# A change to a kernel

A Trainium2 kernel in raw Bass. Each change is traced through the code before it is run; then its result is given, and at the end why.

## The inputs

From the reference program:

~~~python
kernel_name = 'mk_decoder_preln_d1_seqx_r8_20c5a9'
~~~

The reference program's inputs, by name, type and shape:

~~~text
x: float32 [8, 128, 128]
ctx_1024: float32 [8, 128, 128]
L0_attn_Wq: float32 [128, 128]
L0_attn_Wk: float32 [128, 128]
L0_attn_Wv: float32 [128, 128]
L0_attn_Wo: float32 [128, 128]
L0_attn_log_c: float32 []
L0_attn_log_beta: float32 []
L0_xattn_igate_kernel: float32 [384, 4]
L0_xattn_igate_bias: float32 [4]
L0_xattn_fgate_kernel: float32 [384, 4]
L0_xattn_fgate_bias: float32 [4]
L0_xattn_outnorm_scale: float32 [128]
L0_ffn_router_w: float32 [8, 128]
L0_ffn_gate_w: float32 [8, 128, 256]
L0_ffn_gate_b: float32 [8, 256]
L0_ffn_up_w: float32 [8, 128, 256]
L0_ffn_up_b: float32 [8, 256]
L0_ffn_down_w: float32 [8, 256, 128]
L0_ffn_down_b: float32 [8, 128]
~~~

## The kernel

This version passes the check below. Parts that the changes do not touch are left out, as marked.

~~~python
import numpy as np
import concourse.bass as bass
from concourse import mybir
from contextlib import ExitStack
B, S, D = 8, 128, 128
NT = B * S
H, DH = 16, 8
XH, XD = 4, 32
E, F, FC = 8, 256, 2
CB = 4
NCH = B // CB
CT = CB * S
PB = 2
NP = B // PB
PT_ = PB * S
FRONT_AT = 13
HALF = S // 2
NU = 2 * B
UW = 768
SLOTS = 8
LN_EPS, ATT_EPS, HEAD_EPS = 1e-5, 1e-8, 1e-6
FAR = 1e30
C_ID = 0
C_BLK = 128
C_CM = 256
C_NSEL = 320
C_COL = C_NSEL + XH
(K_ONE, K_C, K_G1, K_G2, K_M3, K_M36, K_EPS, K_SEPS, K_R8, K_HALF, K_1, K_HEPS, K_EPSB) = range(13)
C_IOTA = C_COL + 16
C_TOT = C_IOTA + CB * E
B_ID = 0
B_SEL = 128
B_SEL2 = B_SEL + 8
B_MASK = B_SEL2 + 2 * S
B_SLOT = B_MASK + S
B_TOT = B_SLOT + 4
LN_SHIFT = float(np.exp(2 * (0.693 - 0.25)))
def constants():
# ... lines 39 to 60 left out
    c[:, C_IOTA:] = np.tile(np.arange(E), CB)[None, :]
# ... lines 62 to 73 left out
def head_rows():
    p = np.arange(128)
    return (8 * (p // 32 % 2) + 2 * (p % 4) + p // 64) * DH + p // 4 % DH
def stack_rows():
    r = np.zeros((128, 4, PT_), np.float32)
    row = np.arange(128)
    r[(row // DH % SLOTS == 6) & (row % DH >= 3) & (row % DH < 6)] = 1.0
    return r.astype(mybir.dt.np(mybir.dt.bfloat16))
def decoder_layer(nc, x, ctx, ctx_t, wq_t, wk_t, wv_t, wo_t, log_c, log_beta, ig_k, ig_b, fg_k, fg_b,
# ... lines 83 to 86 left out
    ALU, ACT, AX = mybir.AluOpType, mybir.ActivationFunctionType, mybir.AxisListType
    es = ExitStack()
    with es:
        def sb(name, shape, dt=fp32):
            return es.enter_context(nc.sbuf_tensor(name, shape, dt))
        def over(old, shape, dt=fp32, at=0):
            n = int(np.prod(shape[1:]))
            axes = " ".join("abcd"[:len(shape) - 1])
            flat = old[0:shape[0], at:at + n]
            flat = flat if dt == fp32 else flat.bitcast(dt)
            return flat.rearrange(f"p ({axes}) -> p {axes}", **dict(zip("abcd", shape[1:])))
        def sem(name):
            return es.enter_context(nc.semaphore(name))
        q_dram = nc.dram_tensor("q_split", [NP, 4, SLOTS, DH, 4, PT_], bf16, kind="Internal").ap()
        k_dram = nc.dram_tensor("k_split", [NP, SLOTS, 2, 2, DH, 4, PT_], bf16, kind="Internal").ap()
        n_dram = nc.dram_tensor("n_split", [NP, 2, 2, DH, 4, PT_], bf16, kind="Internal").ap()
        cf = sb("cf", [128, C_TOT])
        cb = sb("cb", [128, B_TOT], bf16)
        ident = cf[:, C_ID:C_ID + 128]
# ... lines 106 to 118 left out
        acc = ctx_sb
        ctx1 = sb("ctx1", [128, B, XH, XD + 1])
        wg_raw = sb("wg_raw", [128, 3, 36])
        wg = sb("wg", [128, 2, 36])
# ... lines 123 to 131 left out
        xn = sb("xn", [128, CB, D])
        xT = sb("xT", [128, NT])
        proj_mem = sb("proj_mem", [128, 8 * CT])
        qkf = over(proj_mem, [128, 2, CT])
        qk_sq = over(proj_mem, [128, 2, CT], at=2 * CT)
        wn = over(proj_mem, [128, 2, CT], at=4 * CT)
        r1 = over(proj_mem, [128, 2, CT], at=6 * CT)
        w1_mem = sb("w1_mem", [128, 2 * CT])
        w1 = over(w1_mem, [128, 2, CT])
        wd = over(proj_mem, [128, E * FC, D])
        u0 = sb("u0", [128, 2, CT], bf16)
        u1 = sb("u1", [128, 2, CT], bf16)
        split_mem = sb("split_mem", [128, NCH * SLOTS * CT])
        split = [split_mem[:, n * SLOTS * CT:(n + 1) * SLOTS * CT].bitcast(bf16)
                 .rearrange("p (s n t) -> p s n t", s=2, n=SLOTS) for n in range(NCH)]
        ctxT = over(split_mem, [128, NT], at=2048)
        ksl = sb("ksl", [128, CT], bf16)
        nsl = sb("nsl", [128, NCH, CT], bf16)
        vab = sb("vab", [128, B, 2, 144])
        sk_, sn_ = ([sb(f"{n}{k}", [128, 4, PT_], bf16) for k in range(2)] for n in ("stk", "stn"))
        sq_ = [sb(f"stq{k}", [128, 8 * PB, 2, HALF], bf16) for k in range(2)]
        v_st = [sb(f"v_st{k}", [128, PB, 144]) for k in range(2)]
        dist_mem = sb("dist_mem", [128, 10 * UW])
        e2 = over(dist_mem, [128, 2, UW])
        l1 = over(dist_mem, [128, 2, UW], at=2 * UW)
        sqn = sb("sqn", [128, UW])
        wt = over(dist_mem, [128, 2, UW], at=4 * UW)
        da = over(dist_mem, [128, 2, UW], at=6 * UW)
        prod = over(dist_mem, [128, 2, UW], at=8 * UW)
        lp = sb("lp", [128, UW])
        m_ge = sb("m_ge", [128, 2, UW], u8)
        m_gt = sb("m_gt", [128, 2, UW], u8)
        dist = sb("dist", [128, 4, UW])
        nm = sb("nm", [128, 8])
        nmr = sb("nmr", [128, 2, 8])
        nmp = sb("nmp", [128, 3, 8], bf16)
        shift = sb("shift", [128, 128], bf16)
        pT = sb("pT", [128, 2, UW])
        o_sb = sb("o_sb", [128, H, DH + 1])
        o_rec = sb("o_rec", [128, H])
        o_n = sb("o_n", [128, H, DH])
        oT = sb("oT", [128, 128])
        xblk = [over(split_mem, [128, CB, XH, S]), over(dist_mem, [128, CB, XH, S], at=4 * NT)]
        frow = over(split_mem, [36, 2, CT], at=3072)
        lf = over(proj_mem, [4, CT], at=4 * CT)
        cs = over(proj_mem, [4, CT], at=5 * CT)
        runmax_all = [over(w1_mem, [128, CT], at=c * CT) for c in range(NCH)]
        runmax = [t[0:4, :] for t in runmax_all]
        arow = over(proj_mem, [36, CT], at=7 * CT)
        aT = sb("aT", [128, NCH, CB, 36])
        enm = sb("enm", [128, NCH, CB, XH])
        dT = over(split_mem, [128, 2, XH, S], at=4096)
        cT = over(split_mem, [128, 2, XH, S], at=5120)
        hs = over(dist_mem, [128, CB, XH, XD + 1], at=6 * NT)
        hden = sb("hden", [128, 3, CB * XH])
        hn = over(split_mem, [128, CB * XH, XD], at=6144)
        hc = over(split_mem, [128, CB * XH, XD], at=6656)
        hq = over(split_mem, [128, CB * XH, XD], at=7168)
        hst = sb("hst", [128, 8, CB * XH])
        lg = sb("lg", [128, CB, E])
        top = sb("top", [128, CB, 8])
        topi = sb("topi", [128, CB, 8], u32)
        rt = sb("rt", [128, 5, CB, E])
        rsum = sb("rsum", [128, 4, CB])
        wts = sb("wts", [128, B, E])
        wtsT = sb("wtsT", [E, CT])
        x3T = over(dist_mem, [128, NT])
        xhi = sb("xhi", [128, NT], fp32r)
        xlo = sb("xlo", [128, NT], fp32r)
        whi = sb("whi", [128, 2, 2, F], fp32r)
        wlo = sb("wlo", [128, 2, 2, F], fp32r)
        sil = over(dist_mem, [128, 2, CT], at=3 * NT)
        hT = over(dist_mem, [128, 4, CT], at=4 * NT)
        P1 = es.enter_context(nc.psum_tensor("P1", [128, 2, 512], fp32))
        P2 = es.enter_context(nc.psum_tensor("P2", [128, 2, 512], fp32))
        P3 = es.enter_context(nc.psum_tensor("P3", [128, 2, 512], fp32))
        PO = es.enter_context(nc.psum_tensor("PO", [128, 512], fp32))
        PM = es.enter_context(nc.psum_tensor("PM", [128, 512], fp32))
        names = ("cf_in par_in cb_in wqkv_in misc_in ctx_in exp_in stack0 v0_in v1_in out_done "
                 "bn_done mv_done lnv_done r0_done nt_done xn_done tr_full xT_done "
                 "v_full nrm_full qkf_done sq_done v_done wn_done split_b split_c split_done low_done "
                 "par_a coef_done init_done chain_a chain_d chain_p "
                 "d2_full n1_full e2_done l1_done sqn_done wt_done lp_done ds_done pT_done shift_done oT_done "
                 "ge_done da_done sel_done prod_done dist_done nm_done o_copied o_done x1_done "
                 "gt_done causal_done nmT_full t_full pv_done oT_full wo_full "
                 "g_full abs_done l1p_done a_done rT_full aT_done enm_done ex_full dT_done cT_done "
                 "hs_done hq_done hr_done "
                 "lg_full lg_done re_done rexp_done wts_done wT_full wT_done bias_full acc_done xhl_done "
                 "w_ready whi_done gu_full sil_done h_done y_full y_done qk_full par_ln o_rec_done nm0_done nm1_done nm2_done nm3_done "
                 "qk2_full hh_full hc_done hvar_done xhi_done wg_done xblk0 passed blk_done zeroed").split()
        sm = {n: sem(n) for n in names}
# ... lines 223 to 226 left out
        class At:
            def __init__(self, i, k):
                self.i, self.k = i, k
            def __add__(self, d):
                return At(self.i, self.k + d)
            def __sub__(self, d):
                return At(self.i, self.k - d)
            def there(self):
                return self.i is not None or 0 <= self.k < NU
            def n(self, more=0):
                v = self.k + more
                if self.i is None:
                    return v if v > 0 else None
                assert v > 0, "a wait on a register stays above zero"
                return self.i * 4 + v
            def batch(self, more=0):
                v = 2 * (self.k // 4) + (self.k % 2) + more
                if self.i is None:
                    return v
                assert v > 0, "a wait on a register stays above zero"
                return self.i * 2 + v
            def ends_batch(self):
                return self.k % 4 >= 2 and self.there()
        def wait(eng, name, n):
            if n is None or (isinstance(n, int) and n <= 0):
                return
            eng.wait_ge(sm[name], n)
        def pass_waits(eng):
            eng.sem_inc(sm["passed"], 1)
        def steps(eng, step, first, last, lo, hi, front):
            for s in range(first, lo):
                step(At(None, s))
            with eng.Fori(0, (hi - lo + 1) // 4) as i:
                for j in range(4):
                    step(At(i, lo + j))
            for s in range(hi + 1, NU + 5):
                if s <= last:
                    step(At(None, s))
                if 0 <= s - FRONT_AT < 5:
                    front(0, s - FRONT_AT)
# ... lines 267 to 296 left out
        def linker(eng, name):
            count = [0]
            def link(ins):
                count[0] += 1
                ins.then_inc(sm[name], 1)
                eng.wait_ge(sm[name], count[0])
            return link
        NO = {(k, c): 2 * k + c for k in range(3) for c in range(NCH)}
        def chunk(t, c):
            return t[:, c * CB:(c + 1) * CB, :]
        def tok(t, c, b=None):
            return t[:, c * CT:(c + 1) * CT] if b is None else t[:, c * CT + b * S:c * CT + (b + 1) * S]
        def wide(t, *shape):
            return t.broadcast_to(list(shape))
        def load_stack(sp, bp, k):
            n = bass.ds(bp, 1)
            for j in range(2):
                r = slice(j * HALF, (j + 1) * HALF)
                q = q_dram[n, 2 * j + k].rearrange("a s d g (m t) -> (a s d) (g m) t", t=HALF)
                sp.dma_start(sq_[k][r, :, j, :], q).then_inc(stack_in[k], 16)
                sp.dma_start(sk_[k][r, :, :], k_dram[n, :, j, k].rearrange("a s d g t -> (a s) d (g t)")).then_inc(stack_in[k], 16)
                last = slice(j * HALF + HALF - DH, (j + 1) * HALF)
                sp.dma_start(sn_[k][last, :, :], n_dram[n, j, k].rearrange("a d g t -> (a d) (g t)")).then_inc(stack_in[k], 16)
        def load_values(sp, bp, k):
            sp.dma_start(v_st[k][:, :, :], vab[:, bass.ds(bp * PB, PB), k, :]).then_inc(sm[f"v{k}_in"], 16)
        def cross_bank(m):
            return (PO, PM)[m % 2] if m < CB else P1[:, m % 2, :]
        def back_banks(c):
            return (PM[:, :], PO[:, :]) if c == 0 else (P3[:, 0, :], P3[:, 1, :])
        @block.sync
        def _(sp):
# ... lines 328 to 380 left out
            def next_stack(bp, k):
                sp.wait_ge(sm["d2_full"], bp * 4 + (2 * k - 2))
                sp.wait_ge(sm["n1_full"], bp * 4 + (2 * k - 2))
                load_stack(sp, bp, k)
            def next_values(bp, k):
                sp.wait_ge(sm["pv_done"], bp * 4 + (2 * k - 2))
                load_values(sp, bp, k)
            for k in range(2):
# ... lines 389 to 401 left out
        def _(pool):
# ... lines 403 to 444 left out
            def zeros(s):
                if s == 5:
                    for n in range(NP):
                        pool.wait_ge(stored[n], 96)
                    pool.memset(arow[:, :], 0.0)
                    pool.memset(w1_mem[:, :], 0.0)
                    pool.memset(xblk[0][:, :, :, :], 0.0).then_inc(sm["xblk0"], 1)
# ... lines 452 to 460 left out
            pool.wait_ge(sm["ctx_in"], 32)
            pool.tensor_copy(ctx1[:, :, :, 0:XD], ctx_sb[:, :, :].rearrange("p b (h d) -> p b h d", h=XH)).then_inc(sm["par_a"], 1)
            pool.wait_ge(sm["exp_in"], 48)
            def prepare(z, e, slot):
                w = wgu[:, bass.ds(e, 1), :, :].rearrange("p a g f -> p (a g f)")
                hi = whi[:, slot].rearrange("p g f -> p (g f)")
                lo = wlo[:, slot].rearrange("p g f -> p (g f)")
                if not isinstance(z, int) or z >= 2:
                    pool.wait_ge(sm["gu_full"], z * 2 - 2)
                pool.tensor_copy(hi, w).then_inc(sm["whi_done"], 1)
                pool.wait_ge(sm["whi_done"], z + 1)
                pass_waits(pool)
                pool.tensor_tensor(lo, w, hi, ALU.subtract).then_inc(sm["w_ready"], 1)
# ... lines 474 to 482 left out
        def _(act):
            link = linker(act, "chain_a")
            A = act.activation
            act.preload_act_table_set("natural_log_exp_and_others")
            def parameters():
                act.wait_ge(sm["cf_in"], 16)
                act.wait_ge(sm["par_in"], 32)
                link(A(par_w[:, 0, :], par[:, :], ACT.Abs))
                link(A(par_w[:, 1, :], par_w[:, 0, :], ACT.Exp, scale=-1.0))
                A(par_w[:, 2, :], par_w[:, 1, :], ACT.Ln, bias=col(K_1)).then_inc(sm["par_ln"], 1)
            def rstd_start(n, var, eps, done, before, store):
                act.wait_ge(sm[before], n)
                link(A(store[0], var, ACT.Ln, bias=eps))
                A(store[1], store[0], ACT.Exp, scale=-0.5).then_inc(sm[done], 1)
            def norm_rstd(n):
                wait(act, "xn_done", CB * (n - 1))
                rstd_start(CB * (n + 1), mv[:, n % 2, :, 1], eps_col[:, :], "r0_done", "mv_done",
                           (rs[:, n % 2, 0, :], rs[:, n % 2, 1, :]))
            def evacuate_xT(n, src, dst):
                act.wait_ge(sm["tr_full"], n + 1)
                A(dst, src, ACT.Copy).then_inc(sm["xT_done"], 1)
            act.wait_ge(sm["init_done"], 1)
            norm_rstd(NO[0, 0])
            parameters()
            evacuate_xT(NO[0, 0], PM[:, :], tok(xT, 0))
            norm_rstd(NO[0, 1])
            for c in range(NCH):
                wait(act, "split_b", 2 * c)
                wait(act, "nrm_full", 2 * c)
                for s in range(2):
                    act.wait_ge(sm["qk_full"], 2 * c + s + 1)
                    sign = 1.0 if s == 0 else -2.0
                    A(split[c][:, s, 0:3, :] if s == 0 else split[c][:, s, 1:6:2, :],
                      P1[:, s, :].unsqueeze(1).broadcast_to([128, 3, CT]), ACT.Copy, scale=sign)
                    A(qkf[:, s, :], P1[:, s, :], ACT.Copy, scale=sign).then_inc(sm["qkf_done"], 1)
                    A(qk_sq[:, s, :], P1[:, s, :], ACT.Square).then_inc(sm["sq_done"], 1)
                if c == 0:
                    evacuate_xT(NO[0, 1], PM[:, :], tok(xT, 1))
                act.wait_ge(sm["v_full"], c + 1)
                act.wait_ge(sm["init_done"], 2)
                for k in range(2):
                    va = vab[:, c * CB:(c + 1) * CB, k, 0:72].rearrange("p b (h n) -> p b h n", n=DH + 1)
                    A(va[:, :, :, 0:DH], P3[:, 0, :].rearrange("p (b k h n) -> p b k h n", b=CB, k=2, h=8)[:, :, k, :, :],
                      ACT.Copy)
                    for i in range(2):
                        vb = vab[:, c * CB:(c + 1) * CB, k, 72 + 36 * i:108 + 36 * i].rearrange(
                            "p b (j q n) -> p b j q n", j=2, q=2)
                        lo = P3[0:HALF, 0, :].rearrange("p (b m q j n) -> p b m q j n", b=CB, m=4, q=2, j=2)
                        hi = P3[HALF:128, 1, 0:256].rearrange("p (b m j n) -> p b m j n", b=CB, m=4, j=2)
                        A(vb[0:HALF, :, :, 0, 0:DH], lo[:, :, 2 * k + i, 0, :, :], ACT.Copy)
                        last = A(vb[HALF:128, :, :, 1, 0:DH], hi[:, :, 2 * k + i, :, :], ACT.Copy)
                last.then_inc(sm["v_done"], 1)
                act.wait_ge(sm["coef_done"], 1)
                wait(act, "split_done", c)
                for s in range(2):
                    act.wait_ge(sm["nrm_full"], 2 * c + s + 1)
                    bias = {} if s == 0 else {"bias": col(K_C)}
                    A(u0[:, s, :], P2[:, s, :], ACT.Identity, scale=coef[:, :], **bias)
                    A(wn[:, s, :], P2[:, s, :], ACT.Identity, scale=coef[:, :], **bias).then_inc(sm["wn_done"], 1)
            def step(s):
                u, t = s + 1, s - 3
                p = u.k % 2
                ps1, ps2 = (P[:, :, 0:384] for P in (P1, P2))
                def row(t, w=None):
                    r = t[:, :] if w is None else t[:, w, :]
                    return r.rearrange("p (i n) -> p i n", i=2)
                if u.there():
                    wait(act, "d2_full", u.n(1))
                    for w in ("l1_done", "ge_done", "prod_done", "gt_done"):
                        wait(act, w, u.n(-1))
                    A(row(e2, p), ps1, ACT.Relu).then_inc(sm["e2_done"], 1)
                x = s - 5
                if x.ends_batch():
                    act.wait_ge(sm["oT_full"], x.batch(1))
                    A(oT[:, :], PM[:, 0:128], ACT.Copy).then_inc(sm["oT_done"], 1)
                if u.there():
                    wait(act, "e2_done", u.n(1))
                    wait(act, "da_done", u.n(-1))
                    A(l1[:, p, :], e2[:, p, :], ACT.Ln, scale=LN_SHIFT, bias=col(K_SEPS)).then_inc(sm["l1_done"], 1)
                if t.there():
                    wait(act, "t_full", t.n(1))
                    wait(act, "pv_done", t.n(-1))
                    A(row(pT, t.k % 2), P3[:, :, 0:384], ACT.Exp, scale=nbeta[:, :]).then_inc(sm["pT_done"], 1)
                if u.there():
                    wait(act, "n1_full", u.n(1))
                    wait(act, "wt_done", u.n())
                    A(row(sqn), ps2, ACT.Square, scale=col(K_R8), bias=col(K_R8)).then_inc(sm["sqn_done"], 1)
                if s.there():
                    wait(act, "prod_done", s.n(1))
                    wait(act, "ds_done", s.n())
                    A(lp[:, :], prod[:, s.k % 2, :], ACT.Ln, scale=16.0).then_inc(sm["lp_done"], 1)
                if u.there():
                    wait(act, "sqn_done", u.n(1))
                    wait(act, "prod_done", u.n(-1))
                    A(wt[:, p, :], sqn[:, :], ACT.Square, bias=col(K_HALF)).then_inc(sm["wt_done"], 1)
                t = s - 2
                if t.there():
                    wait(act, "nmT_full", t.n(1))
                    wait(act, "t_full", t.n())
                    A(shift[0:24, :], PM[0:24, 0:64].bitcast(bf16), ACT.Copy).then_inc(sm["shift_done"], 1)
                if s.there():
                    wait(act, "lp_done", s.n(1))
                    wait(act, "t_full", s.n(-3))
                    A(dist[:, s.k % 4, :], lp[:, :], ACT.Exp, scale=0.5).then_inc(sm["ds_done"], 1)
            def front(c, k):
                n = NO[1, c]
                if k == 0:
                    norm_rstd(n)
                if k == 2:
                    act.wait_ge(sm["xblk0"], c + 1)
                    act.wait_ge(sm["tr_full"], n + 1)
                    A(tok(xT, c), P1[:, 0, :], ACT.Copy).then_inc(sm["xT_done"], 1)
                    for h in range(XH):
                        r = slice(h * XD, (h + 1) * XD)
                        last = A(xblk[c][r, :, h, :], P1[r, 0, :].rearrange("p (b s) -> p b s", b=CB), ACT.Copy)
                    last.then_inc(sm["blk_done"], 1)
                if k == 3:
                    act.wait_ge(sm["g_full"], c + 1)
                    fr = slice(32, 36)
                    wait(act, "a_done", c)
                    A(frow[fr, 0, :], P1[fr, 1, :], ACT.Abs, bias=gb[fr, :]).then_inc(sm["abs_done"], 1)
                    act.wait_ge(sm["abs_done"], c + 1)
                    link(A(frow[fr, 0, :], frow[fr, 0, :], ACT.Exp, scale=-1.0))
                    A(frow[fr, 0, :], frow[fr, 0, :], ACT.Ln, bias=col(K_1, fr)).then_inc(sm["l1p_done"], 1)
                if k == 4:
                    act.wait_ge(sm["rT_full"], c + 1)
                    A(aT[:, c, :, :], P1[:, 0, 0:144].rearrange("p (b n) -> p b n", b=CB), ACT.Copy).then_inc(sm["aT_done"], 1)
                    act.wait_ge(sm["aT_done"], c + 1)
                    A(enm[:, c, :, :], aT[:, c, :, 32:36], ACT.Exp, scale=-1.0).then_inc(sm["enm_done"], 1)
            def row(m):
                if m < B:
                    act.wait_ge(sm["ex_full"], m + 1)
                    wait(act, "cT_done", m - 1)
                    for h in range(XH):
                        last = A(dT[:, m % 2, h, :], P3[:, m % 2, h * S:(h + 1) * S], ACT.Exp,
                                 bias=aT[:, m // CB, m % CB, h:h + 1])
                    last.then_inc(sm["dT_done"], 1)
            def back(c, k):
# ... lines 621 to 624 left out
                if k == 1:
                    rstd_start(c + 1, hst[:, 2, :], col(K_HEPS), "hr_done", "hvar_done", (hst[:, 3, :], hst[:, 4, :]))
                if k == 2:
                    norm_rstd(n)
                if k == 4:
                    evacuate_xT(n, back_banks(c)[0], tok(x3T, c))
                    act.wait_ge(sm["xT_done"], n + 1)
                    A(tok(xhi, c), tok(x3T, c), ACT.Copy).then_inc(sm["xhi_done"], 1)
                if k == 5:
                    act.wait_ge(sm["re_done"], c + 1)
                    A(rt[:, 2, :, :], rt[:, 1, :, :], ACT.Exp).then_inc(sm["rexp_done"], 1)
                if k == 6:
                    act.wait_ge(sm["wT_full"], c + 1)
                    wait(act, "bias_full", c)
                    A(wtsT[:, :], back_banks(c)[0][0:E, :], ACT.Copy).then_inc(sm["wT_done"], 1)
            def silu(z, e):
                for f in range(FC):
                    n = z * 2 + (f + 1)
                    act.wait_ge(sm["gu_full"], n)
                    wait(act, "h_done", n - 2)
                    P = (P1, P2)[f]
                    pass_waits(act)
                    A(sil[:, f, :], P[:, 0, :], ACT.Silu,
                      bias=gub[:, 0, bass.ds(e * FC + f, 1)]).then_inc(sm["sil_done"], 1)
# ... lines 649 to 653 left out
        def _(dve):
            link = linker(dve, "chain_d")
            V = dve
            V.memset(sq_[0][:, :, :, :], 0.0)
            V.memset(sq_[1][:, :, :, :], 0.0).then_inc(sm["zeroed"], 1)
            def parameters():
                dve.wait_ge(sm["par_in"], 32)
                dve.wait_ge(sm["cf_in"], 16)
                link(V.tensor_scalar(par_w[:, 3, :], par[:, :], 0.0, None, ALU.max))
                dve.wait_ge(sm["par_ln"], 1)
                link(V.tensor_tensor(par_w[:, 3, :], par_w[:, 3, :], par_w[:, 2, :], ALU.add))
                V.tensor_scalar(nbeta[:, :], par_w[:, 3, 1:2], 0.5, -0.25, ALU.add, ALU.mult)
                V.scalar_tensor_tensor(coef[:, :], par_w[:, 3, 0:1], col(K_C), col(K_ONE), ALU.mult,
                                       ALU.add).then_inc(sm["coef_done"], 1)
            def refine(var, eps, r0, t, r):
                link(V.tensor_tensor(t, r0, r0, ALU.mult))
                link(V.scalar_tensor_tensor(t, var, eps, t, ALU.add, ALU.mult))
                link(V.tensor_scalar(t, t, -0.5, 1.5, ALU.mult, ALU.add))
                link(V.tensor_tensor(r, r0, t, ALU.mult))
            def norm_stats(n, src, c):
                p = n % 2
                for b in range(CB):
                    last = V.bn_stats(bst[:, p, b, :], src[:, c * CB + b, :])
                link(last)
                for b in range(CB):
                    V.bn_aggr(mv[:, p, b, :], bst[:, p, b, :]).then_inc(sm["mv_done"], 1)
            def norm_rows(n, src, c):
                p = n % 2
                dve.wait_ge(sm["r0_done"], n + 1)
                refine(mv[:, p, :, 1], LN_EPS, rs[:, p, 1, :], rs[:, p, 2, :], rs[:, p, 4, :])
                wait(dve, "tr_full", n)
                for b in range(CB):
                    V.tensor_scalar(xn[:, b, :], src[:, c * CB + b, :], mv[:, p, b, 0:1], rs[:, p, 4, b:b + 1],
                                    ALU.subtract, ALU.mult).then_inc(sm["xn_done"], 1)
            for c in range(NCH):
                dve.wait_ge(x_in[c], 16)
# ... lines 690 to 692 left out
                    parameters()
            for c in range(NCH):
                for s in range(2):
                    sp_ = split[c][:, s]
                    first = sp_[:, s, :]
                    mid = sp_[:, 3:5, :] if s == 0 else sp_[:, 2:5:2, :]
                    dve.wait_ge(sm["qkf_done"], 2 * c + s + 1)
                    wait(dve, "low_done", 2 * c)
                    V.tensor_tensor(r1[:, s, :], qkf[:, s, :], first, ALU.subtract).then_inc(sm["split_b"], 1)
                    dve.wait_ge(sm["split_b"], 2 * c + s + 1)
                    V.tensor_copy(mid, r1[:, s, :].unsqueeze(1).broadcast_to([128, 2, CT])).then_inc(sm["split_c"], 1)
                for s in range(2):
                    dve.wait_ge(sm["wn_done"], 2 * c + s + 1)
                    link(V.scalar_tensor_tensor(w1[:, s, :], u0[:, s, :], col(K_G1), wn[:, s, :], ALU.mult, ALU.add))
                    link(V.tensor_copy(u1[:, s, :], w1[:, s, :]))
                    dst = split[c][:, 0, 6, :] if s == 0 else ksl[:, :]
                    link(V.scalar_tensor_tensor(dst, u1[:, s, :], col(K_G2), w1[:, s, :], ALU.mult, ALU.add))
                V.tensor_scalar(split[c][:, 1, 7, :], ksl[:, :], col(K_M3), None, ALU.mult)
                V.tensor_scalar(nsl[:, c, :], ksl[:, :], col(K_M36), None, ALU.mult).then_inc(sm["split_done"], 1)
            def step(s):
                def row(t, w):
                    return t[:, w, :].rearrange("p (i n) -> p i n", i=2)
                n1 = P2[:, :, 0:384]
                low, far, near = s - 2, s - 1, s + 1
                if s.there():
                    p = s.k % 2
                    wait(dve, "l1_done", s.n(1))
                    wait(dve, "sqn_done", s.n(1))
                    wait(dve, "dist_done", s.n(-1))
                    V.scalar_tensor_tensor(row(da, p), row(l1, p), 2.0, n1, ALU.mult, ALU.add).then_inc(sm["da_done"], 1)
                    wait(dve, "ge_done", s.n(1))
                    wait(dve, "wt_done", s.n(1))
                    pass_waits(dve)
                    V.copy_predicated(row(wt, p), row(m_ge, p), n1).then_inc(sm["sel_done"], 1)
                if s.there():
                    wait(dve, "sel_done", s.n(1))
                    wait(dve, "lp_done", s.n(-1))
                    V.scalar_tensor_tensor(prod[:, p, :], e2[:, p, :], ATT_EPS, wt[:, p, :], ALU.add,
                                           ALU.mult).then_inc(sm["prod_done"], 1)
                if low.there():
                    wait(dve, "causal_done", low.n(1))
                    d = row(dist, low.k % 4)
                    m = nm[:, :].rearrange("p (i q) -> p i q", i=2)
                    V.tensor_reduce(m[:, :, 0:2], d[:, :, 0:256].rearrange("p i (j n) -> p i j n", j=2), AX.X, ALU.min,
                                    negate=True)
                    V.tensor_reduce(m[:, :, 2:4], d[:, :, 256:384].rearrange("p i (j n) -> p i j n", j=2), AX.X, ALU.min,
                                    negate=True).then_inc(sm["nm0_done"], 1)
                if low.there():
                    wait(dve, "nm0_done", low.n(1))
                    wait(dve, "nmT_full", low.n())
                    V.tensor_copy(nmp[:, 0, :], nm[:, :]).then_inc(sm["nm1_done"], 1)
                t = s - 5
                if t.ends_batch():
                    dve.wait_ge(sm["wo_full"], t.batch(1))
                    b = bass.ds(t.batch(1) - 1, 1)
                    V.tensor_tensor(x1[:, b, :].rearrange("p a d -> p (a d)"), PM[:, 0:128],
                                    x_sb[:, b, :].rearrange("p a d -> p (a d)"), ALU.add).then_inc(sm["x1_done"], 1)
                if near.there():
                    wait(dve, "e2_done", near.n(1))
                    wait(dve, "sel_done", near.n(-1))
                    V.tensor_scalar(m_ge[:, near.k % 2, :], e2[:, near.k % 2, :], ATT_EPS, 0.01, ALU.add,
                                    ALU.is_ge).then_inc(sm["ge_done"], 1)
                if low.there():
                    wait(dve, "nm1_done", low.n(1))
                    V.tensor_tensor(nmr[:, 0, :], nm[:, :], nmp[:, 0, :], ALU.subtract).then_inc(sm["nm2_done"], 1)
                if low.there():
                    wait(dve, "nm2_done", low.n(1))
                    V.tensor_copy(nmp[:, 1, :], nmr[:, 0, :]).then_inc(sm["nm3_done"], 1)
                    wait(dve, "nm3_done", low.n(1))
                    V.tensor_tensor(nmp[:, 2, :], nmr[:, 0, :], nmp[:, 1, :], ALU.subtract).then_inc(sm["nm_done"], 1)
                if far.there():
                    wait(dve, "ds_done", far.n(1))
                    wait(dve, "gt_done", far.n(1))
                    wait(dve, "da_done", far.n(1))
                    pass_waits(dve)
                    V.copy_predicated(dist[:, far.k % 4, :], m_gt[:, far.k % 2, :], da[:, far.k % 2, :]).then_inc(sm["dist_done"], 1)
                t = s - 4
                if t.ends_batch():
                    wait(dve, "pv_done", t.n(1))
                    bl = t.k % 2
                    o = PO[:, bl * 144:(bl + 1) * 144].rearrange("p (h n) -> p h n", n=DH + 1)
                    V.tensor_copy(o_sb[:, :, :], o).then_inc(sm["o_copied"], 1)
                    dve.wait_ge(sm["o_copied"], t.batch(1))
                    V.reciprocal(o_rec[:, :], o_sb[:, :, DH]).then_inc(sm["o_rec_done"], 1)
                    dve.wait_ge(sm["o_rec_done"], t.batch(1))
                    V.tensor_tensor(o_n[:, :, :], o_sb[:, :, 0:DH],
                                    o_rec[:, :].unsqueeze(2).broadcast_to([128, H, DH]), ALU.mult).then_inc(sm["o_done"], 1)
            def front(c, k):
                n = NO[1, c]
                if k == 0:
                    if c == 0:
                        dve.wait_ge(sm["misc_in"], 160)
                        link(V.tensor_copy(wg[:, 0, :], wg_raw[:, 0, :]))
                        V.tensor_tensor(wg[:, 1, :], wg_raw[:, 1, :], wg_raw[:, 2, :], ALU.add).then_inc(sm["wg_done"], 1)
                    dve.wait_ge(sm["x1_done"], CB * (c + 1))
                    norm_stats(n, x1, c)
                if k == 1:
                    norm_rows(n, x1, c)
                if k == 3:
                    fr = slice(32, 36)
                    dve.wait_ge(sm["abs_done"], c + 1)
                    link(V.tensor_scalar(frow[fr, 1, :], P1[fr, 1, :], gb[fr, :], 0.0, ALU.add, ALU.min))
                    dve.wait_ge(sm["l1p_done"], c + 1)
                    link(V.tensor_tensor(lf[:, :], frow[fr, 1, :], frow[fr, 0, :], ALU.subtract))
                    for b in range(CB):
                        cols = slice(b * S, (b + 1) * S)
                        last = V.tensor_tensor_scan(cs[:, cols], col(K_1, slice(0, 4)).to_broadcast([4, S]), lf[:, cols], 0.0, ALU.mult, ALU.add)
                    link(last)
                    wait(dve, "rT_full", c)
                    dve.wait_ge(sm["xblk0"], 1)
                    link(V.scalar_tensor_tensor(arow[0:4, :], P1[0:4, 1, :], gb[0:4, :], cs[:, :], ALU.add, ALU.subtract))
                    for b in range(CB):
                        cols = slice(b * S, (b + 1) * S)
                        last = V.tensor_tensor_scan(runmax[c][:, cols], arow[0:4, cols], arow[0:4, cols], -3e38, ALU.max, ALU.max)
                    link(last)
                    V.tensor_tensor(arow[32:36, :], cs[:, :], runmax[c][:, :], ALU.add).then_inc(sm["a_done"], 1)
            def row(m):
                if m < B:
                    dve.wait_ge(sm["qk2_full"], m + 1)
                    dve.wait_ge(sm["dT_done"], m + 1)
                    wait(dve, "hh_full", m - 1)
                    V.scalar_tensor_tensor(cT[:, m % 2].rearrange("p h s -> p (h s)"), P2[:, m % 2, :], XD ** -0.5,
                                           dT[:, m % 2].rearrange("p h s -> p (h s)"), ALU.mult,
                                           ALU.mult).then_inc(sm["cT_done"], 1)
                if m > 0:
                    dve.wait_ge(sm["hh_full"], m)
                    V.tensor_copy(hs[:, (m - 1) % CB, :, :],
                                  cross_bank(m - 1)[:, 0:132].rearrange("p (h n) -> p h n", h=XH)).then_inc(sm["hs_done"], 1)
            def back(c, k):
                n = NO[2, c]
                full = [128, CB * XH, XD]
                if k == 0:
                    dve.wait_ge(sm["hs_done"], CB * (c + 1))
                    dve.wait_ge(sm["enm_done"], c + 1)
                    hall = hs[:, :, :, :].rearrange("p b h n -> p (b h) n")
                    enm_ = enm[:, c, :, :].rearrange("p b h -> p (b h)")
                    link(V.scalar_tensor_tensor(hden[:, 0, :], hall[:, :, XD], -1.0, enm_, ALU.mult, ALU.max))
                    link(V.tensor_tensor(hden[:, 0, :], hden[:, 0, :], hall[:, :, XD], ALU.max))
                    link(V.tensor_scalar(hden[:, 1, :], hden[:, 0, :], 1e-6, None, ALU.add))
                    link(V.reciprocal(hden[:, 2, :], hden[:, 1, :]))
                    link(V.tensor_tensor(hn[:, :, :], hall[:, :, 0:XD], hden[:, 2, :].unsqueeze(2).broadcast_to(full), ALU.mult))
                    link(V.tensor_reduce(hst[:, 0, :], hn[:, :, :], AX.X, ALU.add))
                    link(V.tensor_scalar(hst[:, 1, :], hst[:, 0, :], 1.0 / XD, None, ALU.mult))
                    V.tensor_tensor(hc[:, :, :], hn[:, :, :], hst[:, 1, :].unsqueeze(2).broadcast_to(full), ALU.subtract).then_inc(sm["hc_done"], 1)
                if k == 1:
                    dve.wait_ge(sm["hq_done"], c + 1)
                    link(V.tensor_reduce(hst[:, 5, :], hq[:, :, :], AX.X, ALU.add))
                    V.tensor_scalar(hst[:, 2, :], hst[:, 5, :], 1.0 / XD, None, ALU.mult).then_inc(sm["hvar_done"], 1)
                if k == 2:
                    dve.wait_ge(sm["hr_done"], c + 1)
# ... lines 843 to 853 left out
                if k == 5:
# ... lines 855 to 875 left out
                    link(V.reciprocal(rsum[:, 3, :], rsum[:, 2, :]))
                    V.tensor_tensor(chunk(wts, c), rt[:, 4, :, :], rsum[:, 3, :].unsqueeze(2).broadcast_to(all_), ALU.mult).then_inc(sm["wts_done"], 1)
                if k == 7:
                    dve.wait_ge(sm["bias_full"], c + 1)
                    V.tensor_tensor(chunk(acc, c), chunk(x2, c), back_banks(c)[1].rearrange("p (b d) -> p b d", b=CB),
                                    ALU.add).then_inc(sm["acc_done"], 1)
            def hidden(z, e, slot):
                for f in range(FC):
                    dve.wait_ge(sm["sil_done"], z * 2 + (f + 1))
                    if not isinstance(z, int) or z >= 2:
                        dve.wait_ge(sm["y_full"], z - 1)
                    V.scalar_tensor_tensor(hT[:, 2 * slot + f, :], (P1, P2)[f][:, 1, :],
                                           gub[:, 1, bass.ds(e * FC + f, 1)], sil[:, f, :], ALU.add,
                                           ALU.mult).then_inc(sm["h_done"], 1)
            def weigh(z, e, c, slot):
                dve.wait_ge(sm["y_full"], z + 1)
                if not isinstance(z, int) or z >= 1:
                    dve.wait_ge(sm["y_done"], z)
                P = (PO, PM)[slot]
                for b in range(CB):
                    t = c * CB + b
                    last = V.scalar_tensor_tensor(acc[:, t, :], P[:, b * D:(b + 1) * D], wts[:, t, bass.ds(e, 1)],
                                                  acc[:, t, :], ALU.mult, ALU.add)
                last.then_inc(sm["y_done"], 1)
# ... lines 900 to 911 left out
        def _(pe):
            def mm(out_, lhsT, rhs, start=True, stop=True, **more):
                return nc.tensor.matmul(out_, lhsT, rhs, start=start, stop=stop, **more)
            def transpose_rows(n, P):
                pe.wait_ge(sm["xn_done"], CB * (n + 1))
                for b in range(CB):
                    last = mm(P[:, b * S:(b + 1) * S], xn[:, b, :], ident, is_transpose=True)
                last.then_inc(sm["tr_full"], 1)
# ... lines 920 to 922 left out
            for c in range(NCH):
# ... lines 924 to 926 left out
                for s, w in enumerate((wq_sb, wk_sb)):
                    wait(pe, "sq_done", 2 * c)
                    mm(P1[:, s, :], w[:, :], tok(xT, c)).then_inc(sm["qk_full"], 1)
                if c == 0:
                    transpose_rows(NO[0, 1], PM)
# ... lines 932 to 938 left out
                for s in range(2):
                    pe.wait_ge(sm["sq_done"], 2 * c + s + 1)
                    mm(P2[:, s, :], headblk, qk_sq[:, s, :]).then_inc(sm["nrm_full"], 1)
            def scores(u, P, right, done):
                k, bl = u.k % 4 // 2, u.k % 2
                keys = bl * S
                for g in range(4):
                    i, j = g // 2, g % 2
                    q = [sq_[k][:, (g * PB + bl) * 2 + m].rearrange("p h t -> p (h t)") for m in range(2)]
                    mm(P[:, i, j * S:(j + 1) * S], q[1], right[k][:, g, keys:keys + S])
                    last = mm(P[:, i, 2 * S + j * HALF:2 * S + (j + 1) * HALF], q[0], right[k][:, g, keys:keys + HALF])
                last.then_inc(sm[done], 1)
            def pair_count(u, each):
                m = (u.k // 4 + 1) * each
                return m if u.i is None else u.i * each + m
            def step(s):
# ... lines 955 to 970 left out
                if t.ends_batch():
                    pe.wait_ge(sm["oT_done"], t.batch(1))
                    mm(PM[:, 0:128], oT[:, :], wo_sb[:, :]).then_inc(sm["wo_full"], 1)
                t = s - 3
                if t.there():
                    wait(pe, "pT_done", t.n(1))
                    k, bl = t.k % 4 // 2, t.k % 2
                    pe.wait_ge(sm[f"v{k}_in"], pair_count(t, 16))
                    v = t.k % 4
                    if v == 0:
                        o = t.batch()
                    elif v == 3:
                        o = t.batch()
                    else:
                        o = None
                    if o is not None:
                        wait(pe, "o_copied", o)
                    out_ = PO[:, bl * 144:(bl + 1) * 144]
                    for i in range(2):
                        for j in range(2):
                            for h in range(2):
                                head = 2 * (4 * k + 2 * i + j) + h
                                hl = 2 * (2 * i + j) + h
                                w = pT[:, t.k % 2, i * 384 + j * S + h * HALF:i * 384 + j * S + (h + 1) * HALF]
                                mm(out_[HALF:128, head * 9:head * 9 + 9], w, v_st[k][:, bl, hl * 9:hl * 9 + 9])
                        for h in range(2):
                            w = pT[:, t.k % 2, i * 384 + 2 * S + h * HALF:i * 384 + 2 * S + (h + 1) * HALF]
# ... lines 998 to 1000 left out
                            if dst is None:
                                dst = out_[0:HALF, (first - 1) * 9:(first - 1) * 9 + 36].rearrange(
                                    "p (q n) -> p q n", n=18)[:, :, 9:18]
                            at = 72 + 36 * i + 18 * h
                            last = mm(dst, w, v_st[k][:, bl, at:at + 18].rearrange("p (q n) -> p q n", q=2))
                    last.then_inc(sm["pv_done"], 1)
                t = s - 2
                if t.there():
                    wait(pe, "nm_done", t.n(1))
                    wait(pe, "shift_done", t.n())
                    x_ = s - 5
                    if x_.ends_batch():
                        wait(pe, "x1_done", x_.batch(1))
                    mm(PM[0:24, 0:64].bitcast(bf16), nmp[:, :, :].rearrange("p a b -> p (a b)"), ident_b,
                       is_transpose=True).then_inc(sm["nmT_full"], 1)
                t = s - 2
                if t.there():
                    wait(pe, "shift_done", t.n(1))
                    wait(pe, "pT_done", t.n())
                    for i in range(2):
                        for q in range(3):
                            cols = slice(q * S, (q + 1) * S)
                            mm(P3[:, i, cols], dist[:, t.k % 4, i * 384 + q * S:i * 384 + (q + 1) * S], ident,
                               stop=False, is_transpose=True)
                            at = B_SEL + 4 * i + q
                            pick = cb[:, at:at + 1].to_broadcast([128, S]) if q < 2 \
                                else cb[:, B_SEL2 + i * S:B_SEL2 + (i + 1) * S]
                            last = mm(P3[:, i, cols], pick, shift[:, :], start=False)
                    last.then_inc(sm["t_full"], 1)
                t = s - 4
                if t.ends_batch():
                    pe.wait_ge(sm["o_done"], t.batch(1))
                    u2 = s - 2
                    if u2.there():
                        wait(pe, "shift_done", u2.n(1))
                    xd = s - 5
                    if t.k % 4 == 3:
                        pe.wait_ge(sm["x1_done"], t.batch())
                    mm(PM[:, 0:128], o_n[:, :, :].rearrange("p h n -> p (h n)"), ident, is_transpose=True).then_inc(sm["oT_full"], 1)
            pe.wait_ge(sm["init_done"], 2)
            pe.wait_ge(sm["cb_in"], 16)
            pe.wait_ge(sm["misc_in"], 160)
            def front(c, k):
                if k == 1:
                    wait(pe, "e2_done", NU)
                    wait(pe, "aT_done", c)
                    transpose_rows(NO[1, c], P1[:, 0, :])
                if k == 2:
                    pe.wait_ge(sm["ctx_in"], 32)
                    pe.wait_ge(sm["wg_done"], 1)
                    pe.wait_ge(sm["xT_done"], NO[1, c] + 1)
                    wait(pe, "a_done", c)
                    mm(P1[0:36, 1, :], wg[:, 0, :], tok(xT, c), stop=False)
                    mm(P1[0:36, 1, :], wg[:, 1, :], tok(ctxT, c), start=False).then_inc(sm["g_full"], 1)
                if k == 4:
                    pe.wait_ge(sm["blk_done"], c + 1)
                    pe.wait_ge(sm["a_done"], c + 1)
                    for b in range(CB):
                        last = mm(P1[:, 0, b * 36:(b + 1) * 36], arow[:, b * S:(b + 1) * S], ident[0:36, 0:36], is_transpose=True)
                    last.then_inc(sm["rT_full"], 1)
            def row(m):
                c, b = m // CB, m % CB
                if m < B:
                    if m == 0:
                        pe.wait_ge(sm["pT_done"], NU)
                        pe.wait_ge(sm["sel_done"], NU)
                        pe.wait_ge(sm["par_a"], 1)
                        pe.wait_ge(sm["o_copied"], B)
                        pe.wait_ge(sm["x1_done"], B)
                    wait(pe, "dT_done", m - 1)
                    for h in range(XH):
                        mm(P3[:, m % 2, h * S:(h + 1) * S], ident_b, cb[:, B_MASK:B_MASK + S], stop=False)
                        pick = cf[:, C_NSEL + h:C_NSEL + h + 1].to_broadcast([128, S])
                        last = mm(P3[:, m % 2, h * S:(h + 1) * S], pick, runmax_all[c][:, b * S:(b + 1) * S],
                                  start=False)
                    last.then_inc(sm["ex_full"], 1)
                    wait(pe, "cT_done", m - 1)
                    mm(P2[:, m % 2, :], tok(ctxT, c, b), xblk[c][:, b].rearrange("p h s -> p (h s)")).then_inc(sm["qk2_full"], 1)
                if m > 0:
                    k = m - 1
                    if k == CB:
                        pe.wait_ge(sm["aT_done"], NCH)
                    pe.wait_ge(sm["cT_done"], k + 1)
                    wait(pe, "hs_done", k - 1)
                    for h in range(XH):
                        last = mm(cross_bank(k)[:, h * 33:(h + 1) * 33], cT[:, k % 2, h, :], ctx1[:, k, h, :])
                    last.then_inc(sm["hh_full"], 1)
            def back(c, k):
                T, U = back_banks(c)
# ... lines 1090 to 1092 left out
                if k == 4:
                    pe.wait_ge(sm["xT_done"], NO[2, c] + 1)
                    for b in range(CB):
                        last = mm(U[:, b * E:(b + 1) * E], tok(x3T, c, b), rw[:, :])
                    last.then_inc(sm["lg_full"], 1)
                if k == 6:
                    pe.wait_ge(sm["wts_done"], c + 1)
                    for b in range(CB):
                        last = mm(T[0:E, b * S:(b + 1) * S], wts[:, c * CB + b, :], ident, is_transpose=True)
                    last.then_inc(sm["wT_full"], 1)
                if k == 7:
# ... lines 1104 to 1108 left out
            def gate_up(z, c, slot):
# ... lines 1110 to 1115 left out
                for f in range(FC):
                    wait(pe, "h_done", z * 2 + (f - 1))
                    P = (P1, P2)[f]
# ... lines 1119 to 1124 left out
            def down(z, e, slot):
# ... lines 1126 to 1130 left out
                P = (PO, PM)[slot]
# ... lines 1132 to 1148 left out
def kernel(**inputs):
# ... lines 1150 to 1171 left out
    args = [nc.dram_tensor(n, v.shape, mybir.dt.from_np(v.dtype), kind="ExternalInput").ap() for n, v in arrays.items()]
    out = nc.dram_tensor("out", (B, S, D), mybir.dt.float32, kind="ExternalOutput").ap()
# ... lines 1174 to 1177 left out
~~~

## The check

Each version is built for the chip and then run in the instruction-level simulator with its race detector on. The run must end, and the outputs must be finite and agree with the reference within bounds. A version can fail by a data race, a semaphore race, a deadlock, NaN or inf, wrong values, a read of memory that it has not written, or a refusal by the build. The simulator fills memory that was never written with NaN and refuses most reads of bytes that still belong to an earlier tile.

## Change 1, to the kernel above

~~~diff
--- before.py
+++ after.py
@@ -551,10 +551,6 @@
                     for w in ("l1_done", "ge_done", "prod_done", "gt_done"):
                         wait(act, w, u.n(-1))
                     A(row(e2, p), ps1, ACT.Relu).then_inc(sm["e2_done"], 1)
-                x = s - 5
-                if x.ends_batch():
-                    act.wait_ge(sm["oT_full"], x.batch(1))
-                    A(oT[:, :], PM[:, 0:128], ACT.Copy).then_inc(sm["oT_done"], 1)
                 if u.there():
                     wait(act, "e2_done", u.n(1))
                     wait(act, "da_done", u.n(-1))
@@ -563,6 +559,10 @@
                     wait(act, "t_full", t.n(1))
                     wait(act, "pv_done", t.n(-1))
                     A(row(pT, t.k % 2), P3[:, :, 0:384], ACT.Exp, scale=nbeta[:, :]).then_inc(sm["pT_done"], 1)
+                x = s - 5
+                if x.ends_batch():
+                    act.wait_ge(sm["oT_full"], x.batch(1))
+                    A(oT[:, :], PM[:, 0:128], ACT.Copy).then_inc(sm["oT_done"], 1)
                 if u.there():
                     wait(act, "n1_full", u.n(1))
                     wait(act, "wt_done", u.n())
@@ -714,6 +714,12 @@
                     return t[:, w, :].rearrange("p (i n) -> p i n", i=2)
                 n1 = P2[:, :, 0:384]
                 low, far, near = s - 2, s - 1, s + 1
+                t = s - 4
+                if t.ends_batch():
+                    wait(dve, "pv_done", t.n(1))
+                    bl = t.k % 2
+                    o = PO[:, bl * 144:(bl + 1) * 144].rearrange("p (h n) -> p h n", n=DH + 1)
+                    V.tensor_copy(o_sb[:, :, :], o).then_inc(sm["o_copied"], 1)
                 if s.there():
                     p = s.k % 2
                     wait(dve, "l1_done", s.n(1))
@@ -724,6 +730,9 @@
                     wait(dve, "wt_done", s.n(1))
                     pass_waits(dve)
                     V.copy_predicated(row(wt, p), row(m_ge, p), n1).then_inc(sm["sel_done"], 1)
+                if t.ends_batch():
+                    dve.wait_ge(sm["o_copied"], t.batch(1))
+                    V.reciprocal(o_rec[:, :], o_sb[:, :, DH]).then_inc(sm["o_rec_done"], 1)
                 if s.there():
                     wait(dve, "sel_done", s.n(1))
                     wait(dve, "lp_done", s.n(-1))
@@ -737,6 +746,10 @@
                                     negate=True)
                     V.tensor_reduce(m[:, :, 2:4], d[:, :, 256:384].rearrange("p i (j n) -> p i j n", j=2), AX.X, ALU.min,
                                     negate=True).then_inc(sm["nm0_done"], 1)
+                if t.ends_batch():
+                    dve.wait_ge(sm["o_rec_done"], t.batch(1))
+                    V.tensor_tensor(o_n[:, :, :], o_sb[:, :, 0:DH],
+                                    o_rec[:, :].unsqueeze(2).broadcast_to([128, H, DH]), ALU.mult).then_inc(sm["o_done"], 1)
                 if low.there():
                     wait(dve, "nm0_done", low.n(1))
                     wait(dve, "nmT_full", low.n())
@@ -766,17 +779,6 @@
                     wait(dve, "da_done", far.n(1))
                     pass_waits(dve)
                     V.copy_predicated(dist[:, far.k % 4, :], m_gt[:, far.k % 2, :], da[:, far.k % 2, :]).then_inc(sm["dist_done"], 1)
-                t = s - 4
-                if t.ends_batch():
-                    wait(dve, "pv_done", t.n(1))
-                    bl = t.k % 2
-                    o = PO[:, bl * 144:(bl + 1) * 144].rearrange("p (h n) -> p h n", n=DH + 1)
-                    V.tensor_copy(o_sb[:, :, :], o).then_inc(sm["o_copied"], 1)
-                    dve.wait_ge(sm["o_copied"], t.batch(1))
-                    V.reciprocal(o_rec[:, :], o_sb[:, :, DH]).then_inc(sm["o_rec_done"], 1)
-                    dve.wait_ge(sm["o_rec_done"], t.batch(1))
-                    V.tensor_tensor(o_n[:, :, :], o_sb[:, :, 0:DH],
-                                    o_rec[:, :].unsqueeze(2).broadcast_to([128, H, DH]), ALU.mult).then_inc(sm["o_done"], 1)
             def front(c, k):
                 n = NO[1, c]
                 if k == 0:
~~~

### Trace

1. Hunks, in order.
   - ACT `step`, removal: the `x = s - 5` block (wait `oT_full`, read PM[:, 0:128], write `oT`, increment `oT_done`) leaves its place after `e2`.
   - ACT `step`, insertion: the same block now follows the `pT` activation.
   - DVE `step`, top: the `t = s - 4` wait on `pv_done` and the copy PO -> `o_sb` (`o_copied`).
   - DVE, after `sel_done`: the reciprocal into `o_rec`.
   - DVE, after `nm0_done`: the multiply into `o_n` (`o_done`).
   - DVE, end: the old joined block goes.

2. Names. On ACT `t` is `s - 3` at the `pT` line, and the moved block uses only `x`. On DVE `t = s - 4` holds through the three pieces; `t = s - 5` is assigned only afterwards, at the x1 block. `bl` and `o` are local to the first piece. Operands, engines and shapes are unchanged, and VectorE may read PSUM.

3. ACT move. Does it close a cycle? With s = 8, x = 3 ends a batch. ACT now needs `t_full` and `pT` of unit 5 before `oT_done`. `t_full(5)` is issued in PE step 7 (t = s - 2). PE step 8 waits `oT_done` before its product with `wo_sb`, and `pv(5)` follows. Nothing ACT needs for `pT(5)` lies behind that wait: `pv_done t.n(-1)` asks only for unit 3, PE step 6. No cycle in the printed lines.

4. PM under the move. The transpose into PM, the ACT read, then PE's write of PM for `wo_full` after `pe.wait_ge(sm["oT_done"], t.batch(1))`: that wait still covers a later read. `oT` itself is rewritten only after `oT_full` of the next batch, which PE issues after the earlier `wo` product; matmuls complete in program order by the Trainium skill (TensorE page). Closed.

5. DVE copy at the top. In step s it waits for `pv(s-4)`, issued in PE step s - 1. PE's waits printed in that step before it are `oT_done` (unit s - 6), `pT_done(s-4)`, `v*_in` and `o_copied`. For unit 3 (v = 3) `o = t.batch()` = 1, the copy of unit 2 at DVE step 6, which is PE step 6 as well; no DVE step 7 work is needed. The score lines of PE `step` are left out, so whether they put a wait on `sel_done(s)` ahead of `pv(s-4)` is not shown.

6. PO between batches. The copy of unit 2 (step 6) reads PO; `pv(3)` writes the same bank and waits `o_copied` >= 1. The copy of unit 3 (step 7) reads PO; `pv(4)` at v = 0 waits `o_copied` >= 2. Ordered as before.

7. `o_sb` and `o_rec`. Reads by the multiply and rewrites by the next step's copy and reciprocal are all on DVE, whose queue the Trainium skill (PSUM page) gives as strict FIFO. Inside one step each read of a fresh value has its wait: `o_copied` then `o_rec_done`, both `t.batch(1)`. Closed.

8. `o_n` is read by another engine: `mm(PM[:, 0:128], o_n[...], ident, is_transpose=True).then_inc(sm["oT_full"], 1)`, at the end of PE step s. Units 2 and 3 end batches in adjacent steps: DVE writes `o_n` at steps 6 and 7, and PE reads the first value at the end of PE step 6. What holds the step 7 write until that read is done?
   - Before: the multiply was last in DVE step 7, after the x1 block, where t = 2 and `dve.wait_ge(sm["wo_full"], t.batch(1))` asks for 1. `wo_full` 1 needs `oT_done` 1, which needs `oT_full` 1. Ordered.
   - After: the multiply precedes that block.

9. Other waits ahead of the new multiply in DVE step 7, low = 5: `pv_done` >= 4 is `pv(3)` of PE step 6, issued before the transpose of that step. `l1_done`, `sqn_done`, `wt_done` >= 8 are ACT step 6 (u = 7); all precede ACT's shift(4) there, which PE's transpose waits for through `wait(pe, "shift_done", u2.n(1))`. So they cannot imply the transpose. `lp_done` asks for unit 5, `dist_done` and `ge_done` are DVE or pool work, `causal_done` >= 6 follows `dist_done(5)` of DVE step 6. `o_rec_done` is DVE's own. In DVE step 6 after the first multiply, `nmT_full` >= 4 and `wo_full` (unit 1, no batch end) do not reach it either.

10. So the write of `o_n` for batch 2 and the PE read for batch 1 have no order between them. The pattern recurs for units 6/7, 10/11 and on; from 4p+3 to the next 4p+6 the earlier `wo_full` wait does intervene. `oT_full` is never waited on by DVE.

11. Weighing: the unordered write of `o_n` against TensorE's read is present on every schedule for a detector that follows semaphores, already at steps 6 and 7. If the write won in time, values would also be wrong, but the detector speaks first. A hang through the left-out score waits is possible and not shown. The forecast is a data race on `o_n`.

Verdict before the run: it fails with a data race (chance of passing: 7 in 100).

### Result

The version failed with a data race.

~~~text
RaceCondition: Single-core race (core 0)
WRITE(o_n) without proper synchronization with prior op READ(o_n) which is PE instruction #282, but this WRITE is only synchronized with PE instructions through #268.
Prior Instruction I-2738 :  PE Matmult wait:S[shift_done]>=R[PE_tmp_2717] out=[dt.float32@PM_set:[[512, 128], [1, 128]]] in=[dt.float32@cf_set:[[372, 128], [1, 128]], dt.float32@o_n_set:[[128, 128], [1, 128]]] start_tensor_calc=True stop_tensor_calc=True is_transpose=True tile_size=(128, 128) tile_position=(0, 0)  update:S[oT_full]++1
Current Instruction I-1522 : DVE TensorTensor wait:S[o_rec_done]>=R[DVE_tmp_1511] out=[dt.float32@o_n_set:[[128, 128], [1, 128]]] in=[dt.float32@o_sb_set:[[144, 128], [9, 16], [1, 8]], dt.float32@o_rec_set:[[16, 128], [1, 16], [0, 8]]] op=AluOpType.mult  update:S[o_done]++1
~~~

## Trying a fix

Steps 8 to 10 found this: DVE I-1522 writes `o_n`, synchronized with PE only through #268, while the transpose I-2738, PE #282, reads it. A repair must supply the missing order: `oT_full` >= 1 before unit 3's multiply, likewise for every `t.k % 4 == 3`.

~~~diff
--- before.py
+++ after.py
@@ -749,4 +749,6 @@
                 if t.ends_batch():
                     dve.wait_ge(sm["o_rec_done"], t.batch(1))
+                    if t.k % 4 == 3:
+                        dve.wait_ge(sm["oT_full"], t.batch())
                     V.tensor_tensor(o_n[:, :, :], o_sb[:, :, 0:DH],
                                     o_rec[:, :].unsqueeze(2).broadcast_to([128, H, DH]), ALU.mult).then_inc(sm["o_done"], 1)
~~~

For unit 3 `t.batch()` is 1, so the second multiply follows the first transpose, issued at the end of PE step 6; unit 6 is covered by the `wo_full` wait of DVE step 8. The count stays above zero on a register. The transpose needs only DVE step 6 in the printed lines. The left-out score waits could still close a cycle, or a second race may appear; both look unlikely. Chance of passing: 86 in 100.

The patched version failed with a data race.

~~~text
RaceCondition: Single-core race (core 0)
WRITE(o_sb) without proper synchronization with prior op READ(o_sb) which is DVE instruction #295, but this WRITE is only synchronized with DVE instructions through #294.
Prior Instruction I-1783 : DVE TensorTensor wait:S[o_rec_done]>=7 out=[dt.float32@o_n_set:[[128, 128], [1, 128]]] in=[dt.float32@o_sb_set:[[144, 128], [9, 16], [1, 8]], dt.float32@o_rec_set:[[16, 128], [1, 16], [0, 8]]] op=AluOpType.mult  update:S[o_done]++1
Current Instruction I-1785 : DVE TensorCopy wait:S[pv_done]>=16 out=[dt.float32@o_sb_set:[[144, 128], [1, 144]]] in=[dt.float32@PO_set+144:[[512, 128], [1, 144]]]  update:S[o_copied]++1
~~~

### A second try, on top of the first

The race on `o_n` no longer shows; the first patch fell short on a second fault of the move. I-1783, DVE #295, waits `o_rec_done` >= 7, so it is the multiply of unit 14 in step 18. I-1785 waits `pv_done` >= 16: the copy of unit 15, first in step 19, ordered with DVE only through #294. No block between them is there for these units, and the `oT_full` wait comes after that copy. Before the change, the `wo_full` >= 7 wait of step 19 preceded it. Step 7 called the pair closed by queue order, but the detector asks for a wait. The split that put the copy at the top set this off. A repair can wait `o_done` >= 7 before the copy; that also covers the rewrite of `o_rec`. Waiting for DVE's own count there adds no dependence on PE.

~~~diff
--- before.py
+++ after.py
@@ -717,4 +717,6 @@
                 t = s - 4
                 if t.ends_batch():
+                    if t.k % 4 == 3:
+                        dve.wait_ge(sm["o_done"], t.batch())
                     wait(dve, "pv_done", t.n(1))
                     bl = t.k % 2
~~~

For unit 15 `t.batch()` is 7, the count the multiply of unit 14 brings, so the copy into `o_sb` and then the reciprocal into `o_rec` follow its reads. That increment lies earlier in DVE's queue, so no cycle arises. Units 6, 10 and 14 keep the intervening `wo_full` wait. Step 19 came near the end of the loop steps, which leaves little room for another hidden race before the later parts. Chance of passing: 91 in 100.

The patched version passed the check.

The run confirms that the two waits suffice in the simulator; the patched version was not run on a chip. They cure the `o_n` fault and keep every moved block in its new place. Given up is the overlap of the multiply of a unit with `t.k % 4 == 3` with the transpose of the batch before. The `o_done` wait has its need shown only for unit 15, and only by the detector: VectorE's queue is strict FIFO, and nothing shown says that a chip would overwrite `o_sb` before the earlier multiply has read it. No other printed place needs mending.

## Why change 1 failed

The deciding rule, from the message and the code, is that a write needs a semaphore path from an earlier reader on another engine. In the passing kernel the multiply stood behind `dve.wait_ge(sm["wo_full"], t.batch(1))`. `wo_full` implies `oT_done`, which implies `oT_full`; the change lifted the multiply above that wait.

The second fault has its own rule, from the second message: the detector asks for a wait or an explicit drain between a read and a later write on VectorE alone too. In steps 6 and 7 the waits on DVE's later counts, such as `nm1_done`, supply it. In steps 18 and 19 those blocks are absent, and the `wo_full` wait stood before the joined block until the change.

By the Trainium skill's overview, unsynchronised access to the same memory by independent engines is a real hazard. A chip could transpose the wrong batch of `o_n`; not run.

The trace in hindsight. The forecast of the trace was right, by the real cause. Step 8 decided it, with step 9 excluding the other waits. The recount of `wo_full`, `pv_done` and `shift_done` for steps 6 and 7 holds, and #268 to #282 confirms that `pv_done` was the newest PE order: 1 `nmT_full` transpose, 12 `t_full` matmuls and the `o_n` transpose make 14. The register waits place the first reported pair in a `Fori` body.

Step 7 closed the `o_sb` rewrite on queue order; for the check that "Closed" was false. The first fault hid that gap, because the detector met the `o_n` pair first; the second run reported it in the last pair of batches, and the patched version adds the wait on `o_done`. Step 5's left-out score waits stay unprinted. Step 9's ordering of `causal_done` after `dist_done` rested on left-out lines.

To carry over. When a write to a single buffer moves earlier within a software-pipelined step, check which wait it now precedes, and whether that wait was what ordered it after the previous read, by another engine or by its own, above all where two batches end in adjacent steps and in the last steps, where other blocks and their waits fall away.
